# A change to a kernel

A Trainium2 kernel in Tile. Each change is traced through the code before it is run; then its result is given, and at the end why.

## The inputs

The reference program's inputs, by name, type and shape:

~~~text
x: float32 [8, 256, 512]
fside_S2_0: float32 [256]
ctx_2048: float32 [8, 256, 512]
mask_BxSx4224_bf0: bool [8, 256, 1056]
L0_attn_Wq: float32 [512, 512]
L0_attn_Wk: float32 [128, 512]
L0_attn_Wv: float32 [128, 512]
L0_attn_Wo: float32 [512, 512]
L0_attn_lambda_q1: float32 [16]
L0_attn_lambda_k1: float32 [16]
L0_attn_lambda_q2: float32 [16]
L0_attn_lambda_k2: float32 [16]
L0_attn_ln_w: float32 [32]
L0_xattn_k: float32 [32, 512]
L0_ffn_gate_up_proj: float32 [8, 704, 512]
L0_ffn_down_proj: float32 [8, 512, 352]
L0_ffn_router_w: float32 [8, 512]
L1_attn_w_qkv: float32 [1536, 512]
L1_attn_w_o: float32 [512, 512]
L1_xattn_wq: float32 [512, 512]
L1_xattn_wk: float32 [512, 512]
L1_xattn_wv: float32 [512, 512]
L1_xattn_wo: float32 [512, 512]
L1_ffn_W_gate: float32 [16, 512]
L1_ffn_W_qkv: float32 [1536, 512]
~~~

## The kernel

This version passes the check below. Parts that the changes do not touch are left out, as marked.

~~~python
import math
from contextlib import ExitStack
import concourse.bass as bass
import concourse.tile as tile
from concourse import mybir
from concourse._compat import with_exitstack
from concourse.masks import make_identity
F32 = mybir.dt.float32
BF16 = mybir.dt.bfloat16
AF = mybir.ActivationFunctionType
ALU = mybir.AluOpType
AX = mybir.AxisListType
PSUM = bass.MemoryType.PSUM
P = 128
B, S, D = 8, 256, 512
NT = B * S // P
TPG = 4
NG = NT // TPG
GT = TPG * P
KB = D // P
# ... lines 21 to 23 left out
LAMBDA_INIT = 0.8 - 0.6 * math.exp(-0.3 * 12)
H1, HD1 = 16, 32
NHEAD = 8
NH = S // NHEAD
E, FF = 8, 352
FCH = [(0, 128), (128, 128), (256, 96)]
KPAD = 128 + D
# ... lines 31 to 36 stand in the diff
    xin = a["x"].rearrange("b s d -> (b s) d").rearrange("(t p) d -> p t d", p=P)
    cin = a["ctx_2048"].rearrange("b s d -> (b s) d").rearrange("(t p) d -> p t d", p=P)
    xout = out.rearrange("b s d -> (b s) d").rearrange("(t p) d -> p t d", p=P)
    const = ctx.enter_context(tc.tile_pool(name="const", bufs=1))
    small = ctx.enter_context(tc.tile_pool(name="small", bufs=4))
    def x_tiles(pool):
        return [pool.tile([P, D], F32, tag=f"x{t}", name=f"x{t}") for t in range(NT)]
    rt = ctx.enter_context(tc.tile_pool(name="m_rt", bufs=1))
    x = []
    x_first = ExitStack()
    x.extend(x_tiles(x_first.enter_context(tc.tile_pool(name="xa", bufs=1))))
# ... lines 48 to 51 left out
    ident = const.tile([P, P], F32, tag="ident", name="ident")
    make_identity(nc, ident)
    ident_b = const.tile([P, P], BF16, tag="ident_b", name="ident_b")
    nc.vector.tensor_copy(ident_b, ident)
    hide_b = const.tile([P, P], BF16, tag="hide_b", name="hide_b")
    nc.gpsimd.memset(hide_b, 0.0)
    nc.gpsimd.affine_select(
# ... lines 59 to 62 left out
        base=0,
        pattern=[[-1, P]],
        channel_multiplier=1,
    )
    pick = const.tile([P, 32], F32, tag="pick", name="pick")
    nc.vector.tensor_reduce(pick, ident.rearrange("p (s j) -> p j s", s=4), AX.X, ALU.add)
# ... lines 69 to 72 left out
    nc.gpsimd.affine_select(
# ... lines 74 to 77 left out
        base=0,
        pattern=[[-1, P]],
        channel_multiplier=1,
# ... lines 81 to 83 left out
    dram = ctx.enter_context(tc.tile_pool(name="dram", bufs=1, space=bass.MemoryType.DRAM))
    filters = dram.tile([NH, P, KPAD], F32, tag="filters", name="filters")
    xd = dram.tile([NT, P, D], F32, tag="xd", name="xd")
    xs = dram.tile([E * ROWS, D], F32, tag="xs", name="xs")
    ys = dram.tile([E * ROWS, D], F32, tag="ys", name="ys")
    ctx_d = dram.tile([P, KB, B * S], F32, tag="ctx_d", name="ctx_d")
# ... lines 90 to 114 left out
    def moments(mv, src):
        st = small.tile([P, 6], F32, tag="bn_st", name="bn_st")
# ... lines 117 to 128 left out
    def transpose(psum, dst, src):
        pt = psum.tile([P, KB, P], F32, tag="tr", name="pt")
        for k in range(KB):
            nc.tensor.transpose(pt[:, k, :], src[:, k * P : (k + 1) * P], ident)
        evacuate(dst, pt)
    def project(ps, lhsT, rhs, n=KB):
        for k in range(n):
            nc.tensor.matmul(ps, lhsT=lhsT(k), rhs=rhs(k), start=(k == 0), stop=(k == n - 1))
    MM, TR = 0.86, 0.45
    def product_steps(tile, lhsT, rhs, done):
        ps = []
        def step(k):
# ... lines 141 to 148 left out
    def turned(pools, dst, src):
        pt = pools.tile([P, KB, P], F32, tag="mm", name="pt")
        for k in range(KB):
            nc.tensor.transpose(pt[:, k, :], src[:, k * P : (k + 1) * P], ident)
        nc.scalar.copy(dst, pt)
    def turned_group(work, pools, g):
        xT = []
        def step(ti):
            if ti == 0:
                xT.append(work.tile([P, KB, GT], F32, tag="xT", name="xT", bufs=1))
            turned(pools, xT[0][:, :, ti * P : (ti + 1) * P], x[g * TPG + ti])
        return xT, [(0, [(TR, lambda ti=ti: step(ti))]) for ti in range(TPG)]
    def group_xT(work, psum, g):
        xT = work.tile([P, KB, GT], F32, tag="xT", name="xT", bufs=1)
# ... lines 163 to 166 left out
        r = work.tile([P, D], F32, tag="row", name="res", bufs=3)
# ... lines 168 to 174 left out
        ps = psum.tile([P, D], F32, tag="mm", name="ps_o")
# ... lines 176 to 202 left out
    def diff_attention():
# ... lines 204 to 218 left out
        for i in range(KB):
            dst = wq[:, :, i * P : (i + 1) * P].rearrange("p k (n d) -> p k n d", d=HD0)
            src = wq_in.rearrange("p k (n i d) -> p k i n d", i=4, d=HD0)[:, :, i]
# ... lines 222 to 226 left out
        half = const.tile([P, 2], F32, tag="half", name="half")
# ... lines 228 to 237 left out
        for i in range(4):
            nc.sync.dma_start(out=lnw[32 * i : 32 * (i + 1), :], in_=a["L0_attn_ln_w"].unsqueeze(1))
        nc.vector.tensor_scalar(
            wo, wo, lnw, 1.0 - LAMBDA_INIT, ALU.mult, ALU.mult
        )
        lv = const.tile([P, 4, HD0], F32, tag="lv", name="lv")
        for i, n in enumerate(("q1", "k1", "q2", "k2")):
            nc.sync.dma_start(
                out=lv[:, i, :],
                in_=a[f"L0_attn_lambda_{n}"].unsqueeze(0).broadcast_to([P, HD0]),
# ... lines 248 to 250 left out
        for i in range(2):
            nc.vector.tensor_tensor(lp[:, i, :], lv[:, 2 * i, :], lv[:, 2 * i + 1, :], ALU.mult)
        nc.vector.tensor_reduce(lam[:, 0:2], lp, AX.X, ALU.add)
        nc.scalar.activation(lam[:, 0:2], lam[:, 0:2], AF.Exp)
        nc.vector.tensor_tensor(lam[:, 2:3], lam[:, 1:2], lam[:, 0:1], ALU.subtract)
        nlam = const.tile([P, 1], F32, tag="nlam", name="nlam")
        nc.vector.tensor_scalar(nlam, lam[:, 2:3], LAMBDA_INIT, None, ALU.subtract)
        clear_slots()
        def prepare(work, pools, g, at, here):
# ... lines 260 to 262 left out
            xT, need = turned_group(work, pools, g)
            def keys(ps):
                for i in range(2):
                    nc.scalar.mul(kz[:, i, :], ps, half[:, i : i + 1])
            need.append(
# ... lines 268 to 277 left out
            for c, first in enumerate((0, 1, 4, 5)):
                need.append((first, feature_block(pools, qT, xT, wq, 0, c, HD0**-0.5)))
            def values(ti, ps=[]):
                if ti == 0:
                    ps.append(pools.tile([P, TPG, P], F32, tag="mm", name="ps_v"))
                project(
                    ps[-1][:, ti, :],
                    lambda k: xT[0][:, k, ti * P : (ti + 1) * P],
                    lambda k: wv[:, k, :],
                )
# ... lines 288 to 299 stand in the diff
                nc.vector.tensor_tensor(y, o, r, ALU.mult)
            else:
                d = work.tile([P, S], F32, tag="second", name="second")
                nc.vector.scalar_tensor_tensor(d, o, nlam, r, ALU.mult, ALU.mult)
# ... lines 304 to 310 stand in the diff
                    nc.tensor.matmul(
                        ps[:, 4 * k : 4 * k + 4], lhsT=sq[:, k, i * P : (i + 1) * P], rhs=quad, start=True, stop=True
                    )
                rr = small.tile([P, H0], F32, tag="rr", name="rr")
                nc.vector.tensor_scalar(rr, ps, 1.0 / 32, EPS, ALU.mult, ALU.add)
                def widen():
                    wide[i] = work.tile([P, H0, 32], F32, tag="wide", name="wide")
                    nc.scalar.copy(wide[i], rr.unsqueeze(2).broadcast_to([P, H0, 32]))
                at(0, "end", lambda: nc.gpsimd.tensor_tensor(rr, rr, neg_half, ALU.pow))
                at(1, "end", widen)
                at(2, "fill", [(TR, lambda: scaled(i))])
            def scaled(i):
                pt = pools.tile([P, KB, P], F32, tag="mm", name="pt_rr")
                for k in range(KB):
                    nc.tensor.transpose(
                        pt[:, k, :],
                        wide[i][:, 4 * k : 4 * k + 4, :].rearrange("p t d -> p (t d)"),
                        ident,
                    )
                y = yT[:, :, i * P : (i + 1) * P]
                nc.vector.tensor_tensor(y, y, pt, ALU.mult)
                at(1, "fill", out_block(pools, yT, i, wo, lambda ps: done(i, ps)))
            def done(i, ps):
                at(1, "mid", add_norm_later(work, t0 + i, ps))
            at(1, "start", lambda: nc.scalar.activation(sq, yT, AF.Square))
            for i in range(2):
                at(1 + i, "fill", [(0.4, lambda i=i: norms(i))])
# ... lines 338 to 367 stand in the diff
                    load_experts()
                kv = work.tile([P, KB, B, NHEAD, NHEAD], F32, tag="kv", name="kv")
                for k in range(KB):
                    (nc.gpsimd if k == KB - 1 else nc.vector).tensor_tensor(
                        kv[:, k],
                        xv[:, k, :, hs].unsqueeze(2).broadcast_to(shape),
                        cv[:, k, :, hs].unsqueeze(3).broadcast_to(shape),
                        ALU.mult,
                    )
                u = work.tile([P, KB, B, NHEAD], F32, tag="u", name="u")
                nc.gpsimd.tensor_tensor(u, xv[:, :, :, hs], cv[:, :, :, hs], ALU.mult)
# ... lines 379 to 385 stand in the diff
                nc.vector.tensor_reduce(us, u, AX.X, ALU.add)
                r = work.tile([P, KB, B, NHEAD], F32, tag="r", name="r")
                nc.gpsimd.tensor_tensor(
                    r,
                    cv[:, :, :, hs],
                    us.unsqueeze(3).broadcast_to([P, KB, B, NHEAD]),
                    ALU.mult,
                )
                nc.gpsimd.tensor_tensor(r, r, xv[:, :, :, hs], ALU.add)
                yc = work.tile([P, KB, B, NHEAD], F32, tag="yc", name="yc")
                for lb in range(KB):
                    ps = psum.tile([P, B, NHEAD, NHEAD], F32, tag="y", name="ps_y")
                    project(
                        ps,
                        lambda k: wt[:, (lb - k) * P : (lb - k + 1) * P],
                        lambda k: kv[:, k],
                        n=lb + 1,
                    )
                    z = work.tile([P, B, NHEAD, NHEAD], F32, tag="z", name="z", bufs=3)
                    nc.vector.tensor_tensor(
                        z, ps, cv[:, lb, :, hs].unsqueeze(2).broadcast_to(shape), ALU.mult
# ... lines 407 to 414 stand in the diff
        nc.vector.tensor_reduce(val, p, AX.X, ALU.max)
        c = pool.tile(shape, F32, tag="fm", name="fm")
        nc.vector.tensor_tensor(c, p, val.unsqueeze(2).broadcast_to(shape), ALU.is_equal)
        nc.vector.tensor_tensor(c, c, iota.unsqueeze(1).broadcast_to(shape), ALU.mult)
        at = pool.tile([P, m], F32, tag="fm_at", name="fm_at")
        nc.vector.tensor_reduce(at, c, AX.X, ALU.min)
        nc.vector.tensor_tensor(
            onehot,
            iota.unsqueeze(1).broadcast_to(shape),
            at.unsqueeze(2).broadcast_to(shape),
            ALU.is_equal,
        )
    def softmax_small(pool, p, n):
        m = p.shape[1]
        shape = [P, m, n]
        mx = pool.tile([P, m], F32, tag="sm_mx", name="sm_mx")
        nc.vector.tensor_reduce(mx, p, AX.X, ALU.max)
        nc.vector.tensor_tensor(p, p, mx.unsqueeze(2).broadcast_to(shape), ALU.subtract)
        nc.scalar.activation(p, p, AF.Exp)
        nc.vector.tensor_reduce(mx, p, AX.X, ALU.add)
        nc.vector.reciprocal(mx, mx)
        nc.vector.tensor_tensor(p, p, mx.unsqueeze(2).broadcast_to(shape), ALU.mult)
    def index_row(pool, n, name):
        r = pool.tile([P, n], F32, tag=name, name=name)
        nc.gpsimd.iota(
            r,
            pattern=[[1, n]],
            base=-n,
            channel_multiplier=0,
            allow_small_or_imprecise_dtypes=True,
        )
        return r
# ... lines 447 to 452 stand in the diff
            nc.sync.dma_start(
# ... lines 454 to 459 stand in the diff
        ones = rt.tile([P, P], F32, tag="ones_m", name="ones_m")
        base = rt.tile([P, E], F32, tag="base", name="base")
        taken = rt.tile([P, PH, E], F32, tag="taken", name="taken")
        v12 = rt.tile([P, 2, NT], F32, tag="v12", name="v12")
        slots = rt.tile([P, 2, NT], mybir.dt.int32, tag="slots", name="slots")
        def clear_slots():
            zero = rt.tile([P, D], F32, tag="zero", name="zero")
            nc.gpsimd.memset(zero, 0.0)
            for e in range(E):
                for region in (xs, ys):
                    nc.sync.dma_start(
                        out=region[e * ROWS : (e + 1) * ROWS, :].rearrange(
                            "(p r) d -> p r d", p=P
                        ),
                        in_=zero.unsqueeze(1).broadcast_to([P, ROWS // P, D]),
                    )
        def load_experts():
# ... lines 477 to 483 stand in the diff
            nc.gpsimd.memset(ones, 1.0)
            nc.gpsimd.affine_select(
                out=before,
                in_=ones,
                compare_op=ALU.is_gt,
                fill=0.0,
                base=0,
                pattern=[[1, P]],
                channel_multiplier=-1,
            )
            nc.gpsimd.iota(
                base,
                pattern=[[ROWS, E]],
                base=0,
                channel_multiplier=0,
                allow_small_or_imprecise_dtypes=True,
# ... lines 500 to 506 stand in the diff
                rstd = rt.tile([P, PH], F32, tag="rs", name="rs_m", bufs=2)
                xn = []
                if half == 0:
                    ps = ps_t.tile([P, E], F32, tag="tr", name="ps_cs")
                    project(ps, lambda k: ones, lambda k: rw[:, k, :])
# ... lines 512 to 522 stand in the diff
                    nc.vector.tensor_scalar(
                        r, r, mv[:, i, 0:1], rstd[:, i : i + 1], ALU.subtract, ALU.mult
                    )
# ... lines 526 to 532 stand in the diff
                    lg,
                    mv[:, :, 0:1].broadcast_to(shape),
                    csum.unsqueeze(1).broadcast_to(shape),
                    ALU.mult,
                )
                nc.vector.tensor_tensor(lg, raw, lg, ALU.subtract)
                nc.vector.tensor_tensor(
                    lg, lg, rstd.unsqueeze(2).broadcast_to(shape), ALU.mult
                )
                softmax_small(rt, lg, E)
                v1 = v12[:, 0, half:NT:2]
                v2 = v12[:, 1, half:NT:2]
                o1 = rt.tile(shape, F32, tag="o1", name="o1", bufs=2)
                o2 = rt.tile(shape, F32, tag="o2", name="o2", bufs=2)
                first_max(rt, lg, E, idx, v1, o1)
                nc.vector.scalar_tensor_tensor(lg, o1, -2.0, lg, ALU.mult, ALU.add)
                first_max(rt, lg, E, idx, v2, o2)
                vs = rt.tile([P, PH], F32, tag="vs", name="vs")
                nc.vector.tensor_tensor(vs, v1, v2, ALU.add)
                nc.vector.reciprocal(vs, vs)
                for v in (v1, v2):
                    nc.vector.tensor_tensor(v, v, vs, ALU.mult)
                o = rt.tile(shape, F32, tag="o12", name="o12", bufs=2)
                nc.vector.tensor_tensor(o, o1, o2, ALU.add)
                for i in range(1, PH):
                    nc.vector.tensor_tensor(
                        taken[:, i, :], taken[:, i - 1, :], o[:, i - 1, :], ALU.add
                    )
                ps = ps_t.tile(shape, F32, tag="tr", name="ps_pl")
                nc.tensor.matmul(ps, lhsT=before, rhs=o, start=True, stop=False)
                nc.tensor.matmul(ps, lhsT=ones, rhs=taken, start=False, stop=True)
                place = rt.tile(shape, F32, tag="place", name="place", bufs=2)
                nc.vector.tensor_tensor(
                    place, ps, base.unsqueeze(1).broadcast_to(shape), ALU.add
                )
                for j, oj in enumerate((o1, o2)):
                    nc.vector.tensor_tensor(oj, oj, place, ALU.mult)
                    sj = rt.tile([P, PH], F32, tag="sj", name="sj", bufs=2)
                    nc.vector.tensor_reduce(sj, oj, AX.X, ALU.add)
                    nc.vector.tensor_copy(slots[:, j, half:NT:2], sj)
# ... lines 573 to 580 stand in the diff
                            out=xs[:, :],
                            out_offset=bass.IndirectOffsetOnAxis(
                                ap=slots[:, j, t : t + 1], axis=0
                            ),
# ... lines 585 to 608 stand in the diff
                c,
                n.unsqueeze(2).broadcast_to(shape),
# ... lines 611 to 657 stand in the diff
                    nc.sync.dma_start(
                        out=d[:m],
                        in_=a["L0_ffn_down_proj"][:, f0 : f0 + m, :].rearrange("e p c -> p e c"),
                    )
# ... lines 662 to 700 stand in the diff
                    nc.scalar.copy(hT[:, 0:2, :], pt[:, 0:2, :])
                    nc.vector.tensor_copy(hT[:96, 2, :], pt[:96, 2, :])
                    po = psum.tile([P, D], F32, tag="o", name="po_m")
                    for i, (_, m) in enumerate(FCH):
                        nc.tensor.matmul(
                            po,
                            lhsT=hT[:m, i, :],
                            rhs=dn[i][:m, bass.ds(e, 1), :],
# ... lines 709 to 726 stand in the diff
            norm = []
            def load():
                nc.sync.dma_start(out=x[t], in_=xd[t])
                for j in range(2):
                    nc.gpsimd.indirect_dma_start(
                        out=y[j],
                        out_offset=None,
                        in_=ys[:, :],
                        in_offset=bass.IndirectOffsetOnAxis(ap=slots[:, j, t : t + 1], axis=0),
                    )
            def add():
                for j in range(2):
                    nc.vector.scalar_tensor_tensor(
                        x[t], y[j], v12[:, j, t : t + 1], x[t], ALU.mult, ALU.add
# ... lines 741 to 747 stand in the diff
            mybir.EngineType.DVE,
            mybir.EngineType.Activation,
            mybir.EngineType.Pool,
        }
        with ExitStack() as st:
            work = st.enter_context(tc.tile_pool(name=f"{name}_work", bufs=2))
            ps_sc = st.enter_context(tc.tile_pool(name=f"{name}_sc", bufs=1, space=PSUM))
            ps_pv = st.enter_context(tc.tile_pool(name=f"{name}_pv", bufs=1, space=PSUM))
            pools = st.enter_context(tc.tile_pool(name=f"{name}_ps", bufs=3, space=PSUM))
            st.enter_context(tc.manual_schedule(engines=engines))
            neg, terms = [], []
            for i in range(2):
                neg.append(work.tile([P, 3, 4, upb], F32, tag=f"neg{i}", name="neg", bufs=1))
                n = work.tile([P, 2, 4, 32], BF16, tag=f"terms{i}", name="terms", bufs=1)
                nc.vector.memset(n, 0.0)
                terms.append(n)
            take = work.tile([P, upb], BF16, tag="take", name="take", bufs=1)
            with nc.allow_low_precision("zeros and ones"):
                nc.vector.tensor_reduce(
                    take, pick[:, : 3 * upb].rearrange("p (t c) -> p c t", t=3), AX.X, ALU.add
# ... lines 768 to 771 left out
            def maxima(u):
# ... lines 773 to 776 left out
                for s in range(4):
                    nc.tensor.matmul(
                        block[:, s, 0:3:2, :],
                        lhsT=ident_b,
                        rhs=hide_b.unsqueeze(1).broadcast_to([P, 2, P]),
# ... lines 782 to 784 left out
                for j, (i, keys) in enumerate(((0, 0), (1, 0), (1, 1))):
                    for s in range(4):
                        rows = slice(32 * s, 32 * s + 32)
                        nc.tensor.matmul(
                            block[:, s, j, :],
                            lhsT=q(rows, c, b * S + i * P, P),
                            rhs=k(rows, c, b * S + keys * P, P),
# ... lines 792 to 794 left out
                nc.vector.tensor_reduce(
                    neg[(u // upb) % 2][:, :, :, c].rearrange("p j s -> p s j"),
                    block,
                    AX.X,
# ... lines 799 to 812 left out
            def turn(n):
                ps = pools.tile([P, 2, P], F32, tag="mm", name="ps_n")
                for i in range(2):
                    for s in range(4):
                        nc.tensor.matmul(
                            ps[32 * s : 32 * s + 32, i, :],
                            lhsT=terms[n % 2][:, i, s, :],
                            rhs=ident_b,
                            start=True,
                            stop=True,
                        )
                negT[n] = work.tile([P, S], BF16, tag="negT", name="negT")
                nc.scalar.copy(negT[n], ps.rearrange("p i c -> p (i c)"))
            def weights(u):
# ... lines 827 to 852 left out
                nc.gpsimd.affine_select(
# ... lines 854 to 857 left out
                    base=0,
                    pattern=[[0, 8], [1, P]],
                    channel_multiplier=-1,
# ... lines 861 to 928 left out
            def need(slot):
# ... lines 930 to 981 left out
    def attention_pools(st, name):
        work = st.enter_context(tc.tile_pool(name=f"{name}_work", bufs=2))
        psum = st.enter_context(tc.tile_pool(name=f"{name}_ps", bufs=1, space=PSUM))
        ps_s = st.enter_context(tc.tile_pool(name=f"{name}_pss", bufs=3, space=PSUM))
        ps_t = st.enter_context(tc.tile_pool(name=f"{name}_pst", bufs=2, space=PSUM))
        class pools:
            @staticmethod
            def tile(shape, dt, tag, name):
                if tag == "tr":
                    return ps_t.tile(shape, dt, tag=tag, name=name)
                return psum.tile(shape, dt, tag=tag, name=name, bufs=2 if tag == "pv" else 1)
        return work, pools, ps_s, ps_t
    def feature_block(pools, r, xT, w, at, c, scale=1.0):
# ... lines 995 to 1015 left out
    def feature_major(work, pools, xT, w, at, tag, scale=None, bufs=2):
# ... lines 1017 to 1027 left out
        ps = pools.tile([P, D], F32, tag="mm", name="ps_t")
# ... lines 1029 to 1032 left out
    def self_weights(w):
        return load_w(w, 0, a["L1_attn_w_qkv"], 3 * D), load_w(
            w, 3 * D * KB, a["L1_attn_w_o"], D
        )
    def self_attention(wqkv, wo, arrive):
# ... lines 1038 to 1040 left out
        def prepare(work, pools, g, at, here):
# ... lines 1042 to 1044 left out
            xT, need = turned_group(work, pools, g)
# ... lines 1046 to 1048 left out
            if g + 1 < NG:
                for ti in range(TPG):
                    load, add, norm = arrive((g + 1) * TPG + ti)
                    first = max(0, 2 * KB * g - 1 + ti)
# ... lines 1053 to 1071 left out
        def finish(work, pools, t0, yT, at):
            def done(i, ps):
# ... lines 1074 to 1083 left out
    def cross_attention(wq, wk, wv, wo):
        def cross_step(work, pools, ps_s, g, ti, qT, kT, v, cx, ctxT):
# ... lines 1086 to 1097 left out
            def products():
# ... lines 1099 to 1101 left out
                t0 = (ti // 2) * 2
# ... lines 1103 to 1107 left out
                y = work.tile([P, D], F32, tag="row", name="y_x", bufs=3)
# ... lines 1109 to 1112 left out
        with ExitStack() as st:
            work, pools, ps_s, ps_t = attention_pools(st, "x")
            pipe = Pipeline()
            for g in range(NG):
                cx = work.tile([P, TPG, D], F32, tag="cx", name="cx_x")
                nc.sync.dma_start(out=cx, in_=cin[:, g * TPG : (g + 1) * TPG, :])
                ctxT = work.tile([P, KB, GT], F32, tag="ctxT", name="ctxT_x")
# ... lines 1120 to 1134 left out
    def routed_attention(wqkv, wg):
        idx = index_row(const, H1, "idx_h")
        def prepare(work, pools, g, at, here):
# ... lines 1138 to 1168 left out
            def key(ti, ps):
                k = k4[:, ti]
                chosen(k[:, 0, :], ps, ind[:, ti, :])
                nc.vector.tensor_copy(k[:, 1:4, :], k[:, 0:1, :].broadcast_to([P, 3, HD1]))
            def keys_turned():
                pt = pools.tile([P, TPG, P], F32, tag="mm", name="pt_k")
                for ti in range(TPG):
                    nc.tensor.transpose(
                        pt[:, ti, :], k4[:, ti].rearrange("p r d -> p (r d)"), ident
                    )
                nc.scalar.copy(kT, pt.rearrange("p t q -> p (t q)"))
            xT, need = turned_group(work, pools, g)
            need.append((0, [(0.8, gates)]))
            need.append((0, feature_block(pools, qT, xT, wqkv, 0, 0, HD1**-0.5)))
            for ti in range(TPG):
                need.append(
                    (0, token_block(pools, xT, wqkv, D, ti, lambda ps, ti=ti: key(ti, ps)))
                )
            need.append((0, feature_block(pools, qT, xT, wqkv, 0, 1, HD1**-0.5)))
            need.append((0, [(TR, keys_turned)]))
            for c in range(2, KB):
                need.append((c, feature_block(pools, qT, xT, wqkv, 0, c, HD1**-0.5)))
            for ti in range(TPG):
                need.append(
# ... lines 1193 to 1200 left out
            return (
                need,
# ... lines 1203 to 1206 left out
        def finish(work, pools, t0, yT, at):
            def out(i):
                t = t0 + i
                ps = pools.tile([P, KB, P], F32, tag="mm", name="ps_y")
                for k in range(KB):
                    nc.tensor.transpose(ps[:, k, :], yT[:, k, i * P : (i + 1) * P], ident)
                norm = add_norm_later(work, t, ps.rearrange("p k d -> p (k d)"))
                def last():
                    norm()
                    nc.sync.dma_start(out=xout[:, t, :], in_=x[t])
                at(1, "mid", last)
            for i in range(2):
# ... lines 1219 to 1232 stand in the diff
        pool = st_cross.enter_context(tc.tile_pool(name="w_cross", bufs=1))
        w_x = pool.tile([P, 8192], F32, tag="w", name="w_l1x")
        w_cross = []
        def arrive(t):
            load, add, norm = combine(t, w_x)
            def last():
                norm()
                if t == NT - 1:
                    w_cross.extend(cross_weights(w_x))
            return load, add, last
        self_attention(*w_self, arrive)
    with tc.tile_pool(name="w_routed", bufs=1, side="right") as pool:
        w_routed = routed_weights(pool.tile([P, 6400], F32, tag="w", name="w_l1f"))
        cross_attention(*w_cross)
        st_cross.close()
# ... lines 1248 to 1258 left out
_TRANSPOSED = [
# ... lines 1260 to 1263 left out
    "L0_ffn_gate_up_proj",
# ... lines 1265 to 1295 left out
~~~

## The check

Each version is built for the chip and then run in the instruction-level simulator with its race detector on. The run must end, and the outputs must be finite and agree with the reference within bounds. A version can fail by a data race, a semaphore race, a deadlock, NaN or inf, wrong values, a read of memory that it has not written, or a refusal by the build. The simulator fills memory that was never written with NaN and refuses most reads of bytes that still belong to an earlier tile. Tile gives a tile its slot at its first write; tiles of one tag take their slots in the order in which the code first writes them, while other ready work may be reordered; a deadlock over slots is found when the kernel is built.

## Change 1, to the kernel above

~~~diff
--- before.py
+++ after.py
@@ -31,6 +31,7 @@
 NB = 2 * B * S // P + E - 1
 ROWS = B * S + P
 PH = NT // 2
+NE = (PH * 2 * P - E * (P - 1) - 1) // P + 1
 @with_exitstack
 def decoder_kernel(ctx: ExitStack, tc: tile.TileContext, a: dict, out: bass.AP):
     nc = tc.nc
@@ -288,12 +289,30 @@
                 if ti == TPG - 1:
                     nc.scalar.copy(v, ps.pop())
             need.append((9, [(MM, lambda ti=ti: values(ti)) for ti in range(TPG)]))
+            if g:
+                first, n = (0, 0, 6, 11)[g], (0, 6, 5, 5)[g]
+                if g == 1:
+                    for t in range(2):
+                        load_context(work, t)
+                for i in range(n):
+                    need.append((2 * i + 1, [(TR, lambda t=first + i: turn_context(work, pools, t))]))
+                need.sort(key=lambda piece: piece[0])
             return (
                 need,
                 lambda rows, c, at, n: qT[rows, c // 4 * 2 + c % 2, at : at + n],
                 lambda rows, c, at, n: kz[rows, c // 2 % 2, at : at + n],
                 lambda k, h: v[:, k, 32 * (h % 4) : 32 * (h % 4) + 32],
             )
+        cx = {}
+        def load_context(work, t):
+            cx[t] = work.tile([P, D], F32, tag="cx", name="cx")
+            nc.sync.dma_start(out=cx[t], in_=cin[:, t, :])
+        def turn_context(work, pools, t):
+            c = work.tile([P, KB, P], F32, tag="cT", name="cT")
+            turned(pools, c, cx.pop(t))
+            nc.sync.dma_start(out=ctx_d[:, :, t * P : (t + 1) * P], in_=c)
+            if t + 2 < NT:
+                load_context(work, t + 2)
         def gather(work, yT, c, o, r):
             y = yT[:, c // 2 % 2 * 2 + c // 4, :]
             if c % 2 == 0:
@@ -304,7 +323,8 @@
                 nc.gpsimd.tensor_tensor(y, y, d, ALU.add)
         def finish(work, pools, t0, yT, at):
             wide = {}
-            sq = work.tile([P, KB, S], F32, tag="sq", name="sq")
+            n = t0 // 2 % 2 * KB * S
+            sq = w[:, n : n + KB * S].rearrange("p (k s) -> p k s", k=KB)
             def norms(i):
                 ps = pools.tile([P, H0], F32, tag="mm", name="ps_ss")
                 for k in range(KB):
@@ -338,30 +358,29 @@
             return 2 * (0.4 + TR + KB * MM)
         causal_attention("a", prepare, finish, 8, gather)
         st0.close()
-    def long_conv(router, load_experts):
+    def long_conv(router, load_experts, xh, ch, ps_t, meanwhile):
         skip = a["fside_S2_0"]
         with ExitStack() as st:
-            work = st.enter_context(tc.tile_pool(name="c_work", bufs=2, side="right"))
-            xT = work.tile([P, KB, B * S], F32, tag="xT", name="xT_c", bufs=1)
-            ctxT = work.tile([P, KB, B * S], F32, tag="ctxT", name="ctxT", bufs=1)
+            work = st.enter_context(
+                tc.tile_pool(name="c_work", bufs=2, side="right", reuse_waits="tile")
+            )
             psum = st.enter_context(tc.tile_pool(name="c_ps", bufs=6, space=PSUM))
-            ps_t = st.enter_context(tc.tile_pool(name="c_pst", bufs=2, space=PSUM))
             sk = work.tile([P, S], F32, tag="skip", name="skip", bufs=1)
             nc.sync.dma_start(out=sk, in_=skip.unsqueeze(0).broadcast_to([P, S]))
-            for t in range(NT):
-                transpose(ps_t, xT[:, :, t * P : (t + 1) * P], x[t])
-            for t in range(NT):
-                cx = work.tile([P, D], F32, tag="cx", name="cx", bufs=6)
-                nc.sync.dma_start(out=cx, in_=cin[:, t, :])
-                transpose(ps_t, ctxT[:, :, t * P : (t + 1) * P], cx)
-            x_first.close()
-            nc.sync.dma_start(out=ctx_d, in_=ctxT)
+            tokens = ctx_d.rearrange("p k (b i s) -> p k b i s", b=B, i=2)
+            for i in range(2):
+                for k in range(KB):
+                    nc.sync.dma_start(out=ch[i][:, k], in_=tokens[:, k, :, i, :])
+            def turn(t):
+                transpose(ps_t, xh[t % 2][:, :, t // 2, :], x[t])
+            for t in range(0, NT, 2):
+                turn(t)
             route = router(work)
-            xv = xT.rearrange("p k (b s) -> p k b s", b=B)
-            cv = ctxT.rearrange("p k (b s) -> p k b s", b=B)
             shape = [P, B, NHEAD, NHEAD]
             for h in range(NH):
-                hs = slice(h * NHEAD, (h + 1) * NHEAD)
+                i, at = divmod(h * NHEAD, P)
+                hs = slice(at, at + NHEAD)
+                xv, cv = xh[i], ch[i]
                 wt = work.tile([P, D], F32, tag="wt", name="wt", bufs=3)
                 nc.sync.dma_start(out=wt, in_=toeplitz(h))
                 if h == 2:
@@ -379,7 +398,7 @@
                 nc.gpsimd.tensor_tensor(
                     u,
                     u,
-                    sk[:, hs].unsqueeze(1).unsqueeze(1).broadcast_to([P, KB, B, NHEAD]),
+                    sk[:, h * NHEAD : (h + 1) * NHEAD].unsqueeze(1).unsqueeze(1).broadcast_to([P, KB, B, NHEAD]),
                     ALU.mult,
                 )
                 us = work.tile([P, KB, B], F32, tag="us", name="us")
@@ -407,8 +426,15 @@
                     )
                     nc.vector.tensor_reduce(yc[:, lb], z, AX.X, ALU.add)
                 nc.gpsimd.tensor_tensor(xv[:, :, :, hs], r, yc, ALU.add)
+                if h < 2:
+                    for t in range(h * PH + 1, (h + 1) * PH, 2):
+                        turn(t)
+                    if h == 1:
+                        x_first.close()
                 if h % (NH // 2) == NH // 2 - 1:
-                    route(ps_t, xT, h // (NH // 2))
+                    route(ps_t, xv, i)
+                    if i == 0:
+                        meanwhile()
     def first_max(pool, p, n, iota, val, onehot):
         m = p.shape[1]
         shape = [P, m, n]
@@ -447,6 +473,7 @@
     def experts(rt):
         wide = ExitStack()
         gu = [None] * KB
+        sent = []
         tables = {}
         def load_gu(pool, k):
             gu[k] = pool.tile([P, E, 2 * FF], F32, tag=f"gu{k}", name=f"gu{k}")
@@ -454,6 +481,17 @@
                 out=gu[k],
                 in_=a["L0_ffn_gate_up_proj"][:, k * P : (k + 1) * P, :].rearrange("e p c -> p e c"),
             )
+            gu[k] = gu[k][:, :, :FF], gu[k][:, :, FF:]
+        def load_gu_last(pieces):
+            k = KB - 1
+            gu[k] = [p[:, : E * FF].rearrange("p (e c) -> p e c", c=FF) for p in pieces]
+            for i in range(2):
+                nc.sync.dma_start(
+                    out=gu[k][i],
+                    in_=a["L0_ffn_gate_up_proj"][
+                        :, k * P : (k + 1) * P, i * FF : (i + 1) * FF
+                    ].rearrange("e p c -> p e c"),
+                )
         rw = rt.tile([P, KB, E], F32, tag="rw", name="rw")
         idx = index_row(rt, E, "idx_e")
         before = rt.tile([P, P], F32, tag="before", name="before")
@@ -477,7 +515,7 @@
             pool = wide.enter_context(tc.tile_pool(name="m_gu", bufs=1))
             for k in range(KB - 1):
                 load_gu(pool, k)
-        def router(work):
+        def router(work, rows_late):
             nc.sync.dma_start(
                 out=rw, in_=a["L0_ffn_router_w"].rearrange("(k p) e -> p k e", p=P)
             )
@@ -500,7 +538,7 @@
             )
             nc.vector.memset(taken, 0.0)
             csum = rt.tile([P, E], F32, tag="csum", name="csum")
-            def route(ps_t, xT, half):
+            def route(ps_t, xv, half):
                 tiles = list(range(half, NT, 2))
                 shape = [P, PH, E]
                 mv = rt.tile([P, PH, 2], F32, tag="mv", name="mv_m", bufs=2)
@@ -512,11 +550,13 @@
                     nc.vector.tensor_copy(csum, ps)
                 raw = rt.tile(shape, F32, tag="raw", name="raw", bufs=2)
                 for i, t in enumerate(tiles):
-                    cols = slice(t * P, (t + 1) * P)
                     pt = ps_t.tile([P, KB, P], F32, tag="tr", name="pt_c")
                     for k in range(KB):
-                        nc.tensor.transpose(pt[:, k, :], xT[:, k, cols], ident)
-                    r = work.tile([P, D], F32, tag="xn", name="xn", bufs=PH)
+                        nc.tensor.transpose(pt[:, k, :], xv[:, k, t // 2, :], ident)
+                    if half == 0:
+                        r = work.tile([P, D], F32, tag="xn", name="xn", bufs=PH)
+                    else:
+                        r = rows_late[:, i * D : (i + 1) * D]
                     nc.scalar.copy(r, pt.rearrange("p k c -> p (k c)"))
                     moments(mv[:, i, :], r)
                     rsqrt(rstd[:, i : i + 1], mv[:, i, 1:2], 1.0)
@@ -526,7 +566,7 @@
                     nc.sync.dma_start(out=xd[t], in_=r)
                     xn.append(r)
                     pr = ps_t.tile([P, E], F32, tag="tr", name="ps_r")
-                    project(pr, lambda k: xT[:, k, cols], lambda k: rw[:, k, :])
+                    project(pr, lambda k: xv[:, k, t // 2, :], lambda k: rw[:, k, :])
                     nc.scalar.copy(raw[:, i, :], pr)
                 lg = rt.tile(shape, F32, tag="lg", name="lg", bufs=2)
                 nc.vector.tensor_tensor(
@@ -573,8 +613,7 @@
                 nxt = rt.tile([P, E], F32, tag="nxt", name="nxt", bufs=2)
                 nc.vector.tensor_tensor(nxt, taken[:, PH - 1, :], o[:, PH - 1, :], ALU.add)
                 nc.vector.tensor_copy(taken[:, 0, :], nxt)
-                if half == 1:
-                    block_table(ps_t, nxt)
+                block_table(ps_t, nxt, half)
                 for i, t in enumerate(tiles):
                     for j in range(2):
                         ins = nc.gpsimd.indirect_dma_start(
@@ -585,24 +624,33 @@
                             in_=xn[i],
                             in_offset=None,
                         )
-                        tc.declare_no_dep(
-                            ins.ins, group="dispatch", reason="every token has its own slots"
-                        )
-                        tc.add_to_no_dep_group("dispatch", ins.ins)
+                        why = "every token has its own slots"
+                        for group in ("dispatch0", "dispatch1"):
+                            tc.declare_no_dep(ins.ins, group=group, reason=why)
+                        tc.add_to_no_dep_group(f"dispatch{half}", ins.ins)
+                        if half == 0:
+                            sent.append(ins.ins.name)
             return route
-        def block_table(ps_t, counts):
+        def block_table(ps_t, counts, half):
+            def t8(name):
+                return rt.tile([P, E], F32, tag=name, name=name)
             ps = ps_t.tile([P, E], F32, tag="tr", name="ps_n")
             nc.tensor.matmul(ps, lhsT=ones, rhs=counts, start=True, stop=True)
-            n = rt.tile([P, E], F32, tag="n", name="n_e")
-            nc.vector.tensor_copy(n, ps)
+            n = t8("n_e")
             full = rt.tile([P, NT], F32, tag="full", name="full")
-            nc.gpsimd.iota(
-                full,
-                pattern=[[P, NT]],
-                base=0,
-                channel_multiplier=0,
-                allow_small_or_imprecise_dtypes=True,
-            )
+            blk = rt.tile([P, NB], F32, tag="blk", name="blk")
+            for row, step in ((full, P), (blk, 1)):
+                nc.gpsimd.iota(
+                    row,
+                    pattern=[[step, row.shape[-1]]],
+                    base=0,
+                    channel_multiplier=0,
+                    allow_small_or_imprecise_dtypes=True,
+                )
+            if half == 0:
+                nc.vector.tensor_scalar(n, ps, float(P - 1), None, ALU.subtract)
+            else:
+                nc.vector.tensor_copy(n, ps)
             c = rt.tile([P, E, NT], F32, tag="c_n", name="c_n")
             shape = [P, E, NT]
             nc.vector.tensor_tensor(
@@ -611,47 +659,63 @@
                 full.unsqueeze(1).broadcast_to(shape),
                 ALU.is_gt,
             )
-            nb = rt.tile([P, E], F32, tag="nb", name="nb")
+            nb = t8(f"nb{half}")
             nc.vector.tensor_reduce(nb, c, AX.X, ALU.add)
-            end = rt.tile([P, E], F32, tag="end", name="end")
+            if half == 1:
+                nc.vector.tensor_tensor(nb, nb, tables["done"], ALU.subtract)
+            end = t8("end")
             nc.vector.tensor_copy(end[:, 0:1], nb[:, 0:1])
             for e in range(1, E):
                 nc.vector.tensor_tensor(
                     end[:, e : e + 1], end[:, e - 1 : e], nb[:, e : e + 1], ALU.add
                 )
-            first = rt.tile([P, E], F32, tag="first", name="first")
+            first = t8("first")
             nc.vector.tensor_tensor(first, end, nb, ALU.subtract)
-            blk = rt.tile([P, NB], F32, tag="blk", name="blk")
-            nc.gpsimd.iota(
-                blk,
-                pattern=[[1, NB]],
-                base=0,
-                channel_multiplier=0,
-                allow_small_or_imprecise_dtypes=True,
-            )
-            shape = [P, NB, E]
+            count = NB - NE if half else NE
+            shape = [P, count, E]
+            blk = blk[:, :count]
             bb = blk.unsqueeze(2).broadcast_to(shape)
-            c = rt.tile(shape, F32, tag="c_b", name="c_b")
+            c = rt.tile([P, NB, E], F32, tag="c_b", name="c_b")[:, :count]
             nc.vector.tensor_tensor(c, end.unsqueeze(1).broadcast_to(shape), bb, ALU.is_le)
-            ex = rt.tile([P, NB], F32, tag="ex", name="ex")
+            ex = rt.tile([P, NB], F32, tag="ex", name="ex")[:, :count]
             nc.vector.tensor_reduce(ex, c, AX.X, ALU.add)
             nc.vector.tensor_scalar(ex, ex, float(E - 1), None, ALU.min)
             nc.vector.tensor_tensor(c, first.unsqueeze(1).broadcast_to(shape), bb, ALU.is_le)
             nc.vector.tensor_tensor(c, c, first.unsqueeze(1).broadcast_to(shape), ALU.mult)
-            row = rt.tile([P, NB], F32, tag="row", name="row_b")
+            row = rt.tile([P, NB], F32, tag="row", name="row_b")[:, :count]
             nc.vector.tensor_reduce(row, c, AX.X, ALU.max)
             nc.vector.tensor_tensor(row, blk, row, ALU.subtract)
+            if half == 0:
+                done = tables["done"] = t8("done")
+                nc.vector.tensor_scalar(done, first, -1.0, float(NE), ALU.mult, ALU.add)
+                nc.vector.tensor_scalar(done, done, 0.0, None, ALU.max)
+                nc.vector.tensor_tensor(done, done, nb, ALU.min)
+            else:
+                nc.vector.scalar_tensor_tensor(
+                    c,
+                    idx.unsqueeze(1).broadcast_to(shape),
+                    float(E),
+                    ex.unsqueeze(2).broadcast_to(shape),
+                    ALU.add,
+                    ALU.is_equal,
+                )
+                nc.vector.tensor_tensor(
+                    c, c, tables["done"].unsqueeze(1).broadcast_to(shape), ALU.mult
+                )
+                more = rt.tile([P, NB], F32, tag="more", name="more")[:, :count]
+                nc.vector.tensor_reduce(more, c, AX.X, ALU.add)
+                nc.vector.tensor_tensor(row, row, more, ALU.add)
             nc.vector.tensor_scalar(row, row, float(NT), float(P), ALU.min, ALU.mult)
             nc.vector.scalar_tensor_tensor(row, ex, float(ROWS), row, ALU.mult, ALU.add)
             for name, src in (("ex", ex), ("row", row)):
-                tables[name] = rt.tile([P, NB], mybir.dt.int32, tag=f"i_{name}", name=f"i_{name}")
-                nc.vector.tensor_copy(tables[name], src)
-        def blocks(meanwhile):
+                i = rt.tile([P, count], mybir.dt.int32, tag=f"i_{name}{half}", name=f"i_{name}")
+                nc.vector.tensor_copy(i, src)
+                tables[name, half] = i
+        def blocks(ps_t, buffers, meanwhile):
             with ExitStack() as st:
                 late = st.enter_context(tc.tile_pool(name="m_dn", bufs=1, side="right", reuse_waits="tile"))
                 work = st.enter_context(tc.tile_pool(name="m_work", bufs=2, side="right", reuse_waits="tile"))
                 psum = st.enter_context(tc.tile_pool(name="m_ps", bufs=2, space=PSUM))
-                load_gu(late, KB - 1)
                 dn = []
                 for i, (f0, m) in enumerate(FCH):
                     d = late.tile([P, E, D], F32, tag=f"dn{i}", name=f"dn{i}")
@@ -662,39 +726,56 @@
                     dn.append(d)
                 why = "made on the chip by a minimum with the last one"
                 def gate_up(b):
+                    half = int(b >= NE)
+                    n = b - half * NE
                     e = nc.values_load(
-                        tables["ex"][0:1, b : b + 1],
+                        tables["ex", half][0:1, n : n + 1],
                         engines=(mybir.EngineType.PE,),
                         min_val=0,
                         max_val=E - 1,
                         skip_runtime_bounds_check_because=why,
                     )
                     row = nc.values_load(
-                        tables["row"][0:1, b : b + 1],
+                        tables["row", half][0:1, n : n + 1],
                         engines=(mybir.EngineType.SP,),
                         min_val=0,
                         max_val=E * ROWS - P,
                         skip_runtime_bounds_check_because=why,
                     )
-                    xb = work.tile([P, D], F32, tag="xb", name="xb", bufs=4)
-                    nc.sync.dma_start(out=xb, in_=xs[bass.ds(row, P), :])
+                    xb = buffers[b % len(buffers)]
+                    ins = nc.sync.dma_start(out=xb, in_=xs[bass.ds(row, P), :])
+                    if half == 0:
+                        tc.declare_no_dep(
+                            ins.ins,
+                            group="dispatch1",
+                            reason="all slots of these blocks are of tokens of the first half",
+                        )
+                        for name in sent:
+                            tc.add_manual_dep(
+                                ins.ins,
+                                name,
+                                mybir.DependencyInfo(
+                                    mybir.DependencyClass.Sync, mybir.DependencyReason.DATA
+                                ),
+                                reason="the tokens of the first half",
+                            )
                     xT = work.tile([P, KB, P], F32, tag="xT", name="xT_b")
-                    transpose(psum, xT, xb)
+                    transpose(ps_t, xT, xb)
                     pg = psum.tile([P, FF], F32, tag="g", name="pg")
                     pu = psum.tile([P, FF], F32, tag="u", name="pu")
-                    for ps, at in ((pg, 0), (pu, FF)):
+                    for i, ps in enumerate((pg, pu)):
                         project(
                             ps,
                             lambda k: xT[:, k, :],
-                            lambda k: gu[k][:, bass.ds(e, 1), at : at + FF],
+                            lambda k: gu[k][i][:, bass.ds(e, 1), :],
                         )
-                    h = work.tile([P, FF], F32, tag="h", name="h_b")
+                    h = work.tile([P, FF], F32, tag="h", name="h_b", bufs=3)
                     nc.scalar.activation(h, pg, AF.Sigmoid)
                     nc.vector.tensor_tensor(h, h, pg, ALU.mult)
                     nc.vector.tensor_tensor(h, h, pu, ALU.mult)
                     return e, row, h
                 def down(e, row, h):
-                    pt = psum.tile([P, 3, P], F32, tag="tr", name="pt_m")
+                    pt = ps_t.tile([P, 3, P], F32, tag="tr", name="pt_m")
                     for i, (f0, m) in enumerate(FCH):
                         nc.tensor.transpose(pt[:m, i, :], h[:, f0 : f0 + m], ident)
                     hT = work.tile([P, 3, P], F32, tag="hT", name="hT")
@@ -709,18 +790,18 @@
                             start=(i == 0),
                             stop=(i == len(FCH) - 1),
                         )
-                    y = work.tile([P, D], F32, tag="y", name="y_m", bufs=3)
+                    y = work.tile([P, D], F32, tag="y", name="y_m")
                     evacuate(y, po)
                     nc.sync.dma_start(out=ys[bass.ds(row, P), :], in_=y)
-                last = None
+                behind = []
                 for b in range(NB):
-                    this = gate_up(b)
-                    if last is not None:
-                        down(*last)
-                    last = this
-                    if b == 4:
+                    behind.append(gate_up(b))
+                    if len(behind) > 2:
+                        down(*behind.pop(0))
+                    if b == NE + 5:
                         meanwhile()
-                down(*last)
+                for last in behind:
+                    down(*last)
         def combine(t, buffers):
             n = buffers.shape[-1] // D
             y = [buffers[:, k * D : (k + 1) * D] for k in (2 * t % n, (2 * t + 1) % n)]
@@ -741,7 +822,7 @@
                     )
                 norm.append(norm_later(x[t], x[t]))
             return load, add, lambda: norm[0]()
-        return clear_slots, load_experts, router, blocks, combine, wide
+        return clear_slots, load_experts, load_gu_last, router, blocks, combine, wide
     def causal_attention(name, prepare, finish, upb=KB, gather=None):
         engines = {
             mybir.EngineType.PE,
@@ -1219,14 +1300,39 @@
                 at(1, "fill", [(TR, lambda i=i: out(i))])
             return 2 * TR
         causal_attention("r", prepare, finish)
-    clear_slots, load_experts, router, blocks, combine, wide = experts(rt)
+    clear_slots, load_experts, load_gu_last, router, blocks, combine, wide = experts(rt)
     diff_attention()
-    long_conv(router, load_experts)
     with ExitStack() as st_self:
-        pool = st_self.enter_context(tc.tile_pool(name="w_self", bufs=1, side="right", reuse_waits="tile"))
-        w = pool.tile([P, 8192], F32, tag="w", name="w_l1a")
-        w_self = []
-        blocks(lambda: w_self.extend(self_weights(w)))
+        half = B * P * KB
+        pool = st_self.enter_context(
+            tc.tile_pool(name="w_self", bufs=1, side="right", reuse_waits="tile")
+        )
+        w = pool.tile([P, 2 * half], F32, tag="w", name="w_l1a")
+        with ExitStack() as st_blocks:
+            pool = st_blocks.enter_context(
+                tc.tile_pool(name="c_half", bufs=1, side="right", reuse_waits="tile")
+            )
+            first = pool.tile([P, 2 * half], F32, tag="first", name="first_h")
+            ps_t = st_blocks.enter_context(tc.tile_pool(name="c_pst", bufs=2, space=PSUM))
+            parts = [
+                [m[:, i * half : (i + 1) * half].rearrange("p (k b s) -> p k b s", k=KB, b=B) for m in (first, w)]
+                for i in range(2)
+            ]
+            ends = [first[:, i * half : (i + 1) * half] for i in range(2)]
+            long_conv(
+                lambda work: router(work, w[:, half:]),
+                load_experts,
+                parts[0],
+                parts[1],
+                ps_t,
+                lambda: load_gu_last(ends),
+            )
+            w_self = []
+            blocks(
+                ps_t,
+                [m[:, E * FF + i * D : E * FF + (i + 1) * D] for m in ends for i in range(2)],
+                lambda: w_self.extend(self_weights(w)),
+            )
         wide.close()
         x[:] = x_tiles(ctx.enter_context(tc.tile_pool(name="xb", bufs=1)))
         st_cross = ExitStack()
~~~

### Trace

1. The diff in order.
 - Constant: `NE` is new.
 - Diff attention `prepare`: pieces call `turn_context`; tags `cx` and `cT`, PSUM tag `mm`, DRAM `ctx_d`.
 - Diff attention `finish`: `sq` becomes a slice of `w`, offset 0 or 1024.
 - `long_conv`: `xT`/`ctxT` become `xh`/`ch`; `ps_t` comes from outside; odd tiles are turned after h=0 and h=1; `x_first` closes at h=1; `meanwhile` runs after the first route.
 - Experts: `gu[k]` becomes a pair; `load_gu_last` is new; the second half's rows lie in `rows_late`.
 - Dispatch: two no-dep groups and the list `sent`.
 - `block_table` runs twice, with tables keyed by half.
 - `blocks`: `xb` comes from `buffers`, manual deps are added, `h` has bufs=3, `y` has bufs=2, and the lag is two blocks.
 - Top level: `w`, `first`, `c_pst` and the slices.

2. `NE`: PH=8, so (8·2·128 − 8·127 − 1)//128 + 1 = 1031//128 + 1 = 9. First-half assignments total 2048. The sum of floor(n_e/128) is at least (2048−1016)/128 = 8.06, so at least 9. Nine full blocks always exist. NB = 32+7 = 39, leaving 30 for the second table.

3. Context pieces: (first, n) is (0,6), (6,5), (11,5) for g = 1, 2, 3, hence t = 0..5, 6..10, 11..15, all 16 once. Loads: t=0,1 at g=1; each turn pops t and loads t+2, and the last load is t=15 at t=13. Tag `cx` has two slots; is the slot of t free at load t+2? Its readers, the transposes in `turned`, are written just before. `ctx_d[:, :, t*P:...]` receives [P,4,128], the old layout. The keys reach 11, beside the passing 9 with `upb` 8; the lines that drain `need` are left out.

4. `sq`: `w[:, n : n + KB * S]` is 1024 floats; t0=0 gives 0, t0=2 gives 1024, t0=4 gives 0. What lives in `w[:, 0:2048]`? The definition of `w` in `diff_attention` is left out. The views `dst` of `wq` and `src` of `wq_in` are printed, and a staging area of KB·D = 2048 floats would match the range. No printed line contradicts it. Space: `sq` gave up 2·4096 B; `cx` and `cT` take 4·2048 B, which is equal.

5. Conv buffers: half = 8·128·4 = 4096 floats. `parts[0]` is first[0:4096] and w[0:4096], used as `xh`; `parts[1]` is first[4096:8192] and w[4096:8192], used as `ch`. Tile t is batch t//2, position half t%2, so `xh[t % 2][:, :, t // 2, :]` is right. Even tiles are turned before h=0. After h=0 come t=1,3,5,7, after h=1 come 9,11,13,15. `xh[1]` is first used at h=16 (divmod(128,128) = (1,0)), so every byte is written. h=15 gives at=120, hs=120:128. `ch[i][:, k]` is [P,8,128], and `tokens[:, k, :, i, :]` is the same. `sk` keeps the global index.

6. `x_first.close()` at h=1 comes after the last read of `x[t]`. `load_experts()` opens `m_gu` at h=2, after the close. On the right, `w_self`, `c_half`, then `c_work` or the `m_` pools nest properly.

7. PSUM banks: `c_pst` 2, `c_ps` 6, total 8. Later `c_pst` 2 plus `m_ps` with g, u, o at 2 each, total 8. The Trainium skill's PSUM page gives 8 banks of 2 KiB; `pt_m` and `pt` each fit one.

8. Reuse of `first`: after h=15 the route reads `xh[0]`, then `load_gu_last` writes 8·352 = 2816 floats in each 4096 piece. Could h≥16 still read them? It uses `xh[1]`, `ch[1]`, both in `w`. The `xb` buffers are 2816..3328 and 3328..3840 of each piece, clear of gu and inside 4096. Tile tracks the WAR on the tile.

9. `rows_late` = w[4096:8192] is `ch[1]`; the route of half 1 follows h=31, its last reader. Eight rows of 512 fill 4096 exactly, and `xh[1]` stays intact for the transposes and `project`. Self weights overwrite `w` at b=14; those DMAs carry no no-dep declaration, so they wait for the scatters and the `xd` stores that read it.

10. First table: n = count−127 > 128k holds floor(count/128) times. `done` = min(max(9−first, 0), nb), summing to 9. Example nb = (3,4,5,...): first = 0,3,7, done = 3,4,2. Blocks 0..8 are all valid.

11. Second table: `nxt` carries both halves since `taken[:, 0]` was set to the first total. nb = ceil(total/128) − done ≥ 0, with sum ≤ 30. `idx` is −8..−1; adding 8 and comparing with `ex` selects one expert's `done`, so row = blk − first + done. At a surplus block ex=7 and the row is at or above its block count, clamped at 16, the padding block. No computed block is rewritten. `done`, `nb0`, `nb1`, `i_ex0`, `i_ex1` have their own slots, so reuse of bufs=1 tags loses nothing. `tables["ex", half]` matches the keys written.

12. Early reads of `xs`: `declare_no_dep(... group="dispatch1")` drops the order with the second half's scatters. Do they share bytes? A full first-half block holds ranks below the first count, and second-half ranks start at that count. The rows are disjoint. Could the first scatters be missed? Manual Sync deps on each of the 16 names in `sent` order them. The DMA page of the Trainium skill says only a completion semaphore orders dependent DMAs, and these edges ask for one. For b≥9 the declaration is absent, so `dispatch1` is waited for; the SP sequencer has already waited for `sent` at b=0. Does the exemption hide a hazard elsewhere? `dispatch1` reads `w` and `slots`, while `xb` writes `first`.

13. The clearing of `xs`: a first-half scatter waits for it. A second-half scatter issues later on the Pool sequencer, and semaphore waits happen on the issuing sequencer before dispatch, as the DMA page states. That closes it too.

14. Pipeline: b=0,1,2 hold h0..h2, `down(0)` is written before `gate_up(3)` needs h0's slot, so three slots suffice. At the end two are drained. `pg`, `pu` are consumed inside `gate_up`.

15. Space in `blocks`: right before 32768+22528+49152+24320 = 128768; now 32768+32768+49152+15488 = 130176, growth 1408 B plus a few hundred in `m_rt`. With `m_gu` 67584 the sum is 197760 of about 212992; the rest (`const`, `small`, `m_rt`) is partly left out, so the total cannot be formed. The conv phase lost `cx` (12288 B).

16. Operands: the new PSUM read in `tensor_scalar` is on Vector with one PSUM input; Pool `iota` writes SBUF. All legal.

17. Weighing: no fault is found in the printed lines. The riskiest access is the unordered read `xs[bass.ds(row, P), :]` beside second-half scatters, closed by the floor count with NE=9 and the deps on `sent`. Residual risk lies in the `w` range under `sq`, and in space. The forecast is a pass.

Verdict before the run: it passes the check (chance of passing: 77 in 100).

### Result

The version passed the check.

## Why change 1 passed

A near version failed with a data race:

~~~text
RaceCondition: Single-core race (core 0)
READ(xs_114) without proper synchronization with prior op WRITE(xs_114) that updates DMASW0_49 to 16, but this READ only waited on DMASW0_49 >= 0. Both are SDMA packets (numbered per (queue, engine) ring, over the whole run, in the order their producers registered them): prior is packet #0 on SWDGE queue 0 (qPoolDynamic) engine 2; current is packets on HWDGE queue of SP (qSPDynamicHW) engines 0,1,2,3,4,5,6,7,8,9,10,11,12,13,14,15 (#130 on engine 0): different DMA queues, and nothing but a waited semaphore orders packets across queues. Remedy: wait the earlier DMA's semaphore before issuing the [cut]
[cut]
~~~

From that version to this one:

~~~diff
--- before.py
+++ after.py
@@ -474,4 +474,5 @@
         wide = ExitStack()
         gu = [None] * KB
+        sent = []
         tables = {}
         def load_gu(pool, k):
@@ -628,4 +629,6 @@
                             tc.declare_no_dep(ins.ins, group=group, reason=why)
                         tc.add_to_no_dep_group(f"dispatch{half}", ins.ins)
+                        if half == 0:
+                            sent.append(ins.ins.name)
             return route
         def block_table(ps_t, counts, half):
@@ -748,4 +751,13 @@
                             reason="all slots of these blocks are of tokens of the first half",
                         )
+                        for name in sent:
+                            tc.add_manual_dep(
+                                ins.ins,
+                                name,
+                                mybir.DependencyInfo(
+                                    mybir.DependencyClass.Sync, mybir.DependencyReason.DATA
+                                ),
+                                reason="the tokens of the first half",
+                            )
                     xT = work.tile([P, KB, P], F32, tag="xT", name="xT_b")
                     transpose(ps_t, xT, xb)
~~~

The easiest place to break is the early read `nc.sync.dma_start(out=xb, in_=xs[bass.ds(row, P), :])` for `b < NE`. It is declared independent of group `dispatch1`. That is sound for the second half's scatters: at least ceil((2048 − 8·127)/128) = 9 full blocks exist after the first half, and `NE` is 9. Their rows hold only first-half ranks. The first half's scatters fill those rows (and also rows of blocks that are not yet full), so the read must wait for them.

The line that ensures this is `tc.add_manual_dep(`, with class `Sync`, over every name in `sent`: eight tiles times two slots, 16 scatters. The near version lacks `sent` and this loop. Its run reports a READ of `xs_114` on the SP queue that waited only for `DMASW0_49 >= 0`, where the prior WRITE brings it to 16. That write is packet #0 on the Pool queue, likely a first-half scatter; the message names no half. Likely the scatters' mutual exemptions and the read's `dispatch1` exemption left no automatic edge back to `dispatch0`.

The deciding rule stands in the message and in the Trainium skill's DMA page: different queues give no order, so the full completion increment must be waited for. Reads for `b >= NE` carry no exemption and follow the same waits on SP.

On a chip. No chip run of this version is shown, and a pass in the simulator leaves that open.

The trace in hindsight. The forecast was right. Step 12 decided it: it separates disjoint second-half rows from first-half rows and closes the latter with the edges on `sent`; step 2 supports it with the count of nine. The byte sums of step 15 recount to 128768, 130176 and 197760, a growth of 1408. Step 4 rested on a guess about the left-out definition of `w`, step 3 partly on the left-out draining of `need`, and step 15 on the partly left-out `const` and `small`. The pass settles, for the build and simulator, that space suffices and that `sq` in `w` does no visible harm.

To carry over. When a DMA read is exempted from a later group of scatters into the same DRAM tensor, check both that the exempted rows are provably disjoint and that explicit synchronising edges still reach the earlier scatters that fill the rows read.
